# Log-distance MLP bias followed by cross-head mixing of attention scores

A Trainium2 kernel in raw Bass, and a series of changes to it. Each change is traced through the code, then its result is given.

The kernel walks eight regions of 128 query rows, holding a region in `y` with 16 heads times 8 column blocks on the partitions. GpSimd (and VectorE for some tiles) forms normalised distances in a four-slot `hidden` ring, ScalarE applies the ReLU in place, PE multiplies by `w2_blocks` into `bias`, and VectorE adds that to x. PE then mixes heads per column with block-diagonal `mats` into `main`, which ScalarE copies to `mixed`. During the next region's stage it mixes per row, and VectorE adds that to `mixed` before SP stores it. Counting semaphores such as `hidden_used`, `y_ready`, `main_ready` and `main_taken` order the engines, and in the first region `x_last` and `mixed` also serve as scratch for building the mixing matrices.

## The reference

~~~python
import numpy as np
import jax
import jax.numpy as jnp
def _softmax(x, axis=-1):
    return jax.nn.softmax(x, axis=axis)
def _gelu(x):
    return jax.nn.gelu(x, approximate=True)
def _silu(x):
    return jax.nn.silu(x)
def _sigmoid(x):
    return jax.nn.sigmoid(x)
def _layernorm(x, axis=-1, eps=1e-05):
    m = jnp.mean(x, axis=axis, keepdims=True)
    v = jnp.var(x, axis=axis, keepdims=True)
    return (x - m) / jnp.sqrt(v + eps)
def _scatter_add(tgt, idx, src, axis=0):
    return tgt.at[idx].add(src)
def _segment_sum(src, seg, n):
    return jax.ops.segment_sum(src, seg, n)
kernel_name = 'mk_conv_seq_d2_conv_nchw16_r2_356d16'
def setup_inputs(seed: int=0):
    np.random.seed(seed)
    _w = jnp.asarray
    def _rec_inputs():
        import jax
        import jax.numpy as jnp
        _gk = jax.random.key(seed)
        x = -7.109e-05 + 0.9999 * jax.random.normal(jax.random.fold_in(_gk, 1), (1, 16, 1024, 1024), jnp.float32)
        return x
    x = _rec_inputs()
    def _L0_conv_setup():
        import jax, jax.numpy as jnp
        import numpy as np
        EPS = 1e-06
        key = jax.random.key(seed)
        k0, k1, k2 = jax.random.split(key, 3)
        B, H, S, MW = (1, 16, 1024, 32)
        x = jax.random.normal(k0, (B, H, S, S), dtype=jnp.float32)
        W1 = jax.random.normal(k1, (1, MW), dtype=jnp.float32)
        b1 = jnp.zeros((MW,), dtype=jnp.float32)
        W2 = jax.random.normal(k2, (MW, H), dtype=jnp.float32) * (1.0 / np.sqrt(MW))
        b2 = jnp.zeros((H,), dtype=jnp.float32)
        c = jnp.float32(0.1)
        L_multiplier = jnp.float32(1.0)
        init_L = jnp.float32(512.0)
        return {'x': x, 'W1': W1, 'b1': b1, 'W2': W2, 'b2': b2, 'c': c, 'L_multiplier': L_multiplier, 'init_L': init_L}
    _L0_conv_all = _L0_conv_setup()
    _L0_conv_in = {k: v for k, v in _L0_conv_all.items() if k in ('W1', 'b1', 'W2', 'b2', 'c', 'L_multiplier', 'init_L')}
    del _L0_conv_all
    def _L1_conv_setup():
        import jax, jax.numpy as jnp
        import numpy as np
        B, N, T, S = (1, 16, 1024, 1024)
        G, I = (1, 2)
        M = N // G
        key = jax.random.key(seed)
        ks = jax.random.split(key, 8)
        return {'inputs': jax.random.normal(ks[0], (B, N, T, S), dtype=jnp.float32), 'qw1': jax.random.normal(ks[1], (B, T, G, I, M), dtype=jnp.float32) * 0.05, 'qw2': jax.random.normal(ks[2], (B, T, G, I, M), dtype=jnp.float32) * 0.05, 'kw1': jax.random.normal(ks[3], (B, S, G, I, M), dtype=jnp.float32) * 0.05, 'kw2': jax.random.normal(ks[4], (B, S, G, I, M), dtype=jnp.float32) * 0.05, 'qdd': jax.random.normal(ks[5], (B, T, G, M), dtype=jnp.float32) * 0.05, 'kdd': jax.random.normal(ks[6], (B, S, G, M), dtype=jnp.float32) * 0.05, 'w': jax.random.normal(ks[7], (G, M, M), dtype=jnp.float32) * 0.02}
    _L1_conv_all = _L1_conv_setup()
    _L1_conv_in = {k: v for k, v in _L1_conv_all.items() if k in ('qw1', 'qw2', 'kw1', 'kw2', 'qdd', 'kdd', 'w')}
    del _L1_conv_all
    return {'x': x, 'L0_conv_W1': _L0_conv_in['W1'], 'L0_conv_b1': _L0_conv_in['b1'], 'L0_conv_W2': _L0_conv_in['W2'], 'L0_conv_b2': _L0_conv_in['b2'], 'L0_conv_c': _L0_conv_in['c'], 'L0_conv_L_multiplier': _L0_conv_in['L_multiplier'], 'L0_conv_init_L': _L0_conv_in['init_L'], 'L1_conv_qw1': _L1_conv_in['qw1'], 'L1_conv_qw2': _L1_conv_in['qw2'], 'L1_conv_kw1': _L1_conv_in['kw1'], 'L1_conv_kw2': _L1_conv_in['kw2'], 'L1_conv_qdd': _L1_conv_in['qdd'], 'L1_conv_kdd': _L1_conv_in['kdd'], 'L1_conv_w': _L1_conv_in['w']}
def reference(x, L0_conv_W1, L0_conv_b1, L0_conv_W2, L0_conv_b2, L0_conv_c, L0_conv_L_multiplier, L0_conv_init_L, L1_conv_qw1, L1_conv_qw2, L1_conv_kw1, L1_conv_kw2, L1_conv_qdd, L1_conv_kdd, L1_conv_w):
    import jax
    import jax.numpy as jnp
    def _L0_conv_ref(x, W1, b1, W2, b2, c, L_multiplier, init_L):
        import jax, jax.numpy as jnp
        import numpy as np
        EPS = 1e-06
        S = x.shape[-1]
        idx = jnp.arange(S)
        rel = jnp.tril(idx[:, None] - idx[None, :]).astype(jnp.float32)
        threshold = jnp.abs(L_multiplier * init_L)
        pos = jnp.maximum(rel.max(axis=-1), threshold)[:, None]
        nd = jnp.log(jnp.abs(c * rel) + 1.0) / (jnp.log(jnp.abs(c * pos) + 1.0) + EPS)
        nd = nd.astype(x.dtype)
        h = jax.nn.relu(nd[..., None] * W1[0] + b1)
        bias = jnp.einsum('qkm,mh->qkh', h, W2) + b2
        return x + bias.transpose(2, 0, 1)[None]
    def _L1_conv_ref(inputs, qw1, qw2, kw1, kw2, qdd, kdd, w):
        import jax, jax.numpy as jnp
        import numpy as np
        B, N, T, S = (1, 16, 1024, 1024)
        G, I = (1, 2)
        M = N // G
        b, n, t, s = inputs.shape
        g, m = (w.shape[0], w.shape[1])
        x = inputs.reshape(b, g, m, t, s)
        wi = w + jnp.eye(m, dtype=w.dtype)
        ret = jnp.einsum('BGMTS,GMN->BGNTS', x, wi)
        hq = jnp.einsum('BGMTS,BTGIM->BGITS', x, qw1)
        ret = ret + jnp.einsum('BGITS,BTGIM->BGMTS', hq, qw2)
        hk = jnp.einsum('BGMTS,BSGIM->BGITS', x, kw1)
        ret = ret + jnp.einsum('BGITS,BSGIM->BGMTS', hk, kw2)
        ret = ret + jnp.einsum('BGMTS,BTGM->BGMTS', x, qdd)
        ret = ret + jnp.einsum('BGMTS,BSGM->BGMTS', x, kdd)
        return ret.reshape(b, n, t, s)
    def _gn(v, G=8, eps=1e-05):
        B_, C_, H_, W_ = v.shape
        g = v.reshape(B_, G, C_ // G, H_, W_)
        m = jnp.mean(g, axis=(2, 3, 4), keepdims=True)
        s = jnp.var(g, axis=(2, 3, 4), keepdims=True)
        return ((g - m) / jnp.sqrt(s + eps)).reshape(v.shape)
    def _ln_c(v, eps=1e-06):
        m = jnp.mean(v, axis=1, keepdims=True)
        s = jnp.var(v, axis=1, keepdims=True)
        return (v - m) / jnp.sqrt(s + eps)
    def _ln_t(v, eps=1e-05):
        m = jnp.mean(v, axis=-1, keepdims=True)
        s = jnp.var(v, axis=-1, keepdims=True)
        return (v - m) / jnp.sqrt(s + eps)
    def _to_tokens(v):
        B_, C_, H_, W_ = v.shape
        return v.reshape(B_, C_, H_ * W_).transpose(0, 2, 1)
    def _from_tokens(t, like):
        B_, C_, H_, W_ = like.shape
        return t.transpose(0, 2, 1).reshape(B_, C_, H_, W_)
    x = _L0_conv_ref(x, L0_conv_W1, L0_conv_b1, L0_conv_W2, L0_conv_b2, L0_conv_c, L0_conv_L_multiplier, L0_conv_init_L)
    x = _L1_conv_ref(x, L1_conv_qw1, L1_conv_qw2, L1_conv_kw1, L1_conv_kw2, L1_conv_qdd, L1_conv_kdd, L1_conv_w)
    return x
_drawn_inputs = setup_inputs
def setup_inputs(seed=0):
    import zlib
    import numpy as np
    out = dict(_drawn_inputs(seed))
    spreads = {'L0_conv_b1': (0.0, 0.1), 'L0_conv_b2': (0.0, 0.1)}
    factors = {'L1_conv_qw1': 4.033, 'L1_conv_qw2': 4.011, 'L1_conv_kw1': 3.98, 'L1_conv_kw2': 3.996}
    for name, (base, spread) in spreads.items():
        noise = np.random.default_rng([zlib.crc32(name.encode()), seed]).standard_normal(out[name].shape)
        drawn = base * np.exp(spread * noise) if base else spread * noise
        out[name] = jnp.asarray(drawn.astype(out[name].dtype))
    for name, factor in factors.items():
        out[name] = (out[name] * factor).astype(out[name].dtype)
    return out
~~~

## The kernel

This version passes the check below.

~~~python
import concourse.bass as bass
from concourse import mybir
F32 = mybir.dt.float32
ALU = mybir.AluOpType
ACT = mybir.ActivationFunctionType
P = 128
H = 16
S = 1024
BLOCKS = P // H
W = S // BLOCKS
REGIONS = S // W
HID = 32
SLOTS = P // HID
ROWS = 8
COLS = ROWS * W
BANK = 512
CHUNK = 32
CHUNKS = W // CHUNK
LAG = CHUNK // ROWS
CATCH_UP = (8, 10, 12, 15)
RING = 4
PAIRS = CHUNK // (2 * ROWS)
TILES = W // ROWS
HALF = REGIONS // 2
SETUP_TILES = 2
TABLE = S + W - 1
DMA = 16
PER_CHUNK = BLOCKS * DMA
EPS = 1e-6
def build(nc, x, W1, b1, W2, b2, c, L_mult, init_L, qw1, qw2, kw1, kw2, qdd, kdd, w, out):
    a_mats = nc.dram_tensor("a_mats", (REGIONS, CHUNKS, H, H * CHUNK), F32, kind="Internal").ap()
    b_mats = nc.dram_tensor("b_mats", (BLOCKS, CHUNKS, H, H * CHUNK), F32, kind="Internal").ap()
    from contextlib import ExitStack
    with ExitStack() as ctx:
        def sb(name, shape):
            return ctx.enter_context(nc.sbuf_tensor(name, shape, F32))
        def sem(name):
            return ctx.enter_context(nc.semaphore(name))
        y = sb("y", [P, W, W])
        mixed = sb("mixed", [P, W, W])
        mats = sb("mats", [P, 2, P, CHUNK])
        x_last = sb("x_last", [P, CHUNK, W])
        hidden = sb("hidden", [P, RING, COLS])
        log_table = sb("log_table", [P, TABLE])
        row_scale = sb("row_scale", [P, S])
        w2_blocks = sb("w2_blocks", [P, 2, P])
        ident = sb("ident", [P, P])
        w1_col = sb("w1_col", [P, 1])
        b1_col = sb("b1_col", [P, 1])
        b2_col = sb("b2_col", [P, 2])
        relu_b1 = sb("relu_b1", [P, 1])
        zero_col = sb("zero_col", [P, 1])
        slot_col = sb("slot_col", [P, 1])
        c_col = sb("c_col", [P, 1])
        thr_col = sb("thr_col", [P, 3])
        a_inputs = sb("a_inputs", [P, 896])
        spare_b = mixed[:].rearrange("p t s -> p (t s)")
        spare_a = x_last[:].rearrange("p t s -> p (t s)")
        comp = {"a": spare_a[:, 0:2048], "b": spare_b[:, 0:2048]}
        term = {"a": spare_a[:, 2048:4096], "b": spare_b[:, 2048:4096]}
        turned = {"a": term["a"], "b": spare_b[:, 4096:6144]}
        first = {"a": a_inputs[:, 0:256], "b": spare_b[:, 6144:6400]}
        second = {"a": a_inputs[:, 256:512], "b": spare_b[:, 6400:6656]}
        diag = {"a": a_inputs[:, 512:640], "b": spare_b[:, 6656:6784]}
        w_eye = a_inputs[:, 640:896]
        main = ctx.enter_context(nc.psum_tensor("main", [P, 2, COLS], F32))
        bias = ctx.enter_context(nc.psum_tensor("bias", [P, 2, COLS], F32))
        weights_in = {"a": sem("weights_in_a"), "b": sem("weights_in_b")}
        consts_in = sem("consts_in")
        w2_in = sem("w2_in")
        w1_in = sem("w1_in")
        b2_in = sem("b2_in")
        zeroed = sem("zeroed")
        mats_zeroed = sem("mats_zeroed")
        indices_made = sem("indices_made")
        ident_made = sem("ident_made")
        dve_step = sem("dve_step")
        logs_wanted = sem("logs_wanted")
        logs_made = sem("logs_made")
        tables_made = sem("tables_made")
        comp_made = sem("comp_made")
        a_transposed = sem("a_transposed")
        a_turned = sem("a_turned")
        b_mats_out = sem("b_mats_out")
        a_mats_out = sem("a_mats_out")
        relu_b1_made = sem("relu_b1_made")
        const_bias_made = sem("const_bias_made")
        const_bias_read = sem("const_bias_read")
        x_in = [sem(f"x_in{i}") for i in range(CHUNKS)]
        mats_in = [sem(f"mats_in{i}") for i in range(2)]
        nd_ready = sem("nd_ready")
        nd_dve_ready = sem("nd_dve_ready")
        hidden_ready = sem("hidden_ready")
        hidden_used = sem("hidden_used")
        y_ready = sem("y_ready")
        main_ready = sem("main_ready")
        main_taken = sem("main_taken")
        out_done = sem("out_done")
        def region_tiles(k, T):
            return k * TILES + T
        def hidden_index(k, T, g, groups):
            if groups == 1:
                return k * TILES + T
            return (k - HALF) * (2 * TILES) + (HALF * TILES + g) + T * 2
        def hidden_slot(p, half, g, groups):
            return p * 2 + half if groups == 1 else 2 * half + g
        def nd_by_dve(T_half, g, groups):
            return groups == 2 and T_half == 1 and g == 1
        def nd_index(k, pair_of_tiles, T_half, g, groups):
            if groups == 1:
                return k * TILES + pair_of_tiles * 2 + T_half
            if nd_by_dve(T_half, g, groups):
                return (k - HALF) * (TILES // 2) + pair_of_tiles
            return (k - HALF) * (3 * TILES // 2) + pair_of_tiles * 3 + (HALF * TILES + 2 * T_half + g)
        def make_nd(eng, dst, t0, g):
            logs = log_table[:, bass.ds(t0 - SLOTS * W * g, ROWS)]
            scales = row_scale[:, bass.ds(t0, ROWS)]
            return eng.tensor_tensor(dst.rearrange("p (j s) -> p j s", j=ROWS),
                                     bass.AP(logs.tensor, logs.offset, [list(logs.ap[0]), [1, ROWS], [1, W]]),
                                     bass.AP(scales.tensor, scales.offset, [list(scales.ap[0]), [1, ROWS], [0, W]]),
                                     ALU.mult)
        def b_tile(k, T):
            return k * (2 * TILES) + (SETUP_TILES + T)
        def a_tile(k, T):
            return k * (2 * TILES) + (SETUP_TILES + TILES + T)
        def b_chunk(k, cc):
            return k * (2 * CHUNKS) + cc
        def a_chunk(k, cc):
            return k * (2 * CHUNKS) + (CHUNKS + cc)
        def tiles_before(chunk):
            return chunk * (2 * PAIRS) + SETUP_TILES
        def ring_use(chunk_of, k, cc):
            return k * CHUNKS + (chunk_of(0, cc) // 2 + 1)
        def wait(eng, semaphore, count):
            if not (isinstance(count, int) and count <= 0):
                eng.wait_ge(semaphore, count)
        def each_pair(eng, body, unrolled=False):
            if unrolled:
                for p in range(PAIRS):
                    body(p)
            else:
                with eng.Fori(0, PAIRS) as p:
                    body(p)
        def stages(eng, stage):
            stage(0, mix_a=False, groups=1)
            with eng.Fori(1, HALF) as k:
                stage(k, mix_a=True, groups=1)
            with eng.Fori(HALF, REGIONS) as k:
                stage(k, mix_a=True, groups=2)
            stage(REGIONS, mix_a=True, groups=0)
        def stage_steps(mix_a, groups):
            if not mix_a:
                return [(None, [T]) for T in range(TILES)]
            if not groups:
                return [(T, []) for T in range(TILES)]
            steps, done = [], 0
            for T in range(TILES):
                upto = T - LAG if T < TILES - len(CATCH_UP) else CATCH_UP[T - TILES + len(CATCH_UP)]
                steps.append((T, list(range(done, upto + 1))))
                done = max(done, upto + 1)
            return steps
        def rows(tile, first_row, n):
            return tile[:, bass.ds(first_row, n), :].rearrange("p t s -> p (t s)")
        def slot_of(ring, slot):
            return ring[:, bass.ds(slot, 1), :].rearrange("p o c -> p (o c)")
        block = ctx.enter_context(nc.Block())
        @block.sync
        def _(sp):
            def load_compact(part, v1, v2, vd):
                for dst, src in ((first[part], v1), (second[part], v2)):
                    sp.dma_start(dst.rearrange("p (b i) -> p b i", b=BLOCKS),
                                 src.rearrange("o (b p) g i m -> p (o b) (g i m)", p=P)).then_inc(weights_in[part], DMA)
                sp.dma_start(diag[part].rearrange("p (b m) -> p b m", b=BLOCKS),
                             vd.rearrange("o (b p) g m -> p (o b) (g m)", p=P)).then_inc(weights_in[part], DMA)
            def load_biases():
                for q in range(SLOTS):
                    part = slice(HID * q, HID * (q + 1))
                    sp.dma_start(w1_col[part, :], W1.rearrange("o m -> m o")).then_inc(w1_in, DMA)
                    sp.dma_start(b1_col[part, :], b1.rearrange("(m o) -> m o", o=1)).then_inc(w1_in, DMA)
            sp.dma_start(c_col[:], c.partition_broadcast(P)).then_inc(consts_in, DMA)
            sp.dma_start(thr_col[:, 0:1], L_mult.partition_broadcast(P)).then_inc(consts_in, DMA)
            sp.dma_start(thr_col[:, 1:2], init_L.partition_broadcast(P)).then_inc(consts_in, DMA)
            load_compact("b", kw1, kw2, kdd)
            load_biases()
            def load_x(k, cc):
                into = x_last[:] if cc == CHUNKS - 1 else y[:, cc * CHUNK:(cc + 1) * CHUNK, :]
                for b in range(BLOCKS):
                    sp.dma_start(into[H * b:H * (b + 1)],
                                 x[0, :, bass.ds(k * W + cc * CHUNK, CHUNK), b * W:(b + 1) * W]).then_inc(x_in[cc], DMA)
            def store(k, cc):
                sp.wait_ge(main_taken, tiles_before(a_chunk(k, cc) + 1))
                for b in range(BLOCKS):
                    sp.dma_start(out[0, :, bass.ds(k * W + cc * CHUNK, CHUNK), b * W:(b + 1) * W],
                                 mixed[H * b:H * (b + 1), cc * CHUNK:(cc + 1) * CHUNK, :]).then_inc(out_done, DMA)
            def load_mats(chunk_of, k, cc):
                wait(sp, main_ready, tiles_before(chunk_of(k, cc) - 1))
                slot = cc % 2
                for b in range(BLOCKS):
                    dst = mats[H * b:H * (b + 1), slot, H * b:H * (b + 1), :].rearrange("p n e -> p (n e)")
                    if chunk_of is b_chunk:
                        src = b_mats[b, cc]
                    else:
                        src = a_mats[bass.ds(k, 1), cc].rearrange("o m f -> (o m) f")
                    sp.dma_start(dst, src).then_inc(mats_in[slot], DMA)
            def save_mats(part, mat, taken, done):
                for half in range(2):
                    sp.wait_ge(taken, half + 1)
                    src = turned[part][:, half * COLS:(half + 1) * COLS].rearrange("p (j e) -> p j e", e=CHUNK)
                    dst = mat[:, :, half * (H // 2):(half + 1) * (H // 2), :].rearrange(
                        "b j m (n e) -> (m n) (b j) e", e=CHUNK)
                    sp.dma_start(dst, src).then_inc(done, DMA)
            def stage(k, mix_a, groups):
                if mix_a:
                    if groups:
                        sp.wait_ge(y_ready, region_tiles(k, 0))
                        load_x(k, CHUNKS - 1)
                    load_mats(a_chunk, k - 1, 0)
                    load_mats(a_chunk, k - 1, 1)
                else:
                    load_x(k, 0)
                    sp.wait_ge(zeroed, 2)
                    for q in range(SLOTS):
                        sp.dma_start(bass.AP(w2_blocks, HID * q * 2 * P + H * q, [[2 * P, HID], [P + P // 2, 2], [1, H]]),
                                     bass.AP(W2.tensor, W2.offset, [[H, HID], [0, 2], [1, H]])).then_inc(w2_in, DMA)
                    load_compact("a", qw1, qw2, qdd)
                    sp.dma_start(w_eye, w.rearrange("g m n -> g (m n)").partition_broadcast(P))\
                        .then_inc(weights_in["a"], DMA)
                    for b in range(BLOCKS):
                        sp.dma_start(b2_col[H * b:H * (b + 1), 0:1], b2.rearrange("(h o) -> h o", o=1)).then_inc(b2_in, DMA)
                    for cc in range(1, CHUNKS):
                        load_x(k, cc)
                    save_mats("b", b_mats, main_taken, b_mats_out)
                    sp.wait_ge(b_mats_out, 2 * DMA)
                    sp.wait_ge(mats_zeroed, 2)
                for cc in range(CHUNKS):
                    if mix_a:
                        if groups and cc < CHUNKS - 1:
                            sp.wait_ge(main_ready, tiles_before(a_chunk(k - 1, cc) + 1))
                            load_x(k, cc)
                        if cc + 2 < CHUNKS:
                            load_mats(a_chunk, k - 1, cc + 2)
                        elif groups:
                            load_mats(b_chunk, k, cc + 2 - CHUNKS)
                        store(k - 1, cc)
                    elif cc < 2:
                        load_mats(b_chunk, k, cc)
                if groups:
                    load_mats(b_chunk, k, 2)
                    if not mix_a:
                        save_mats("a", a_mats, a_turned, a_mats_out)
                    load_mats(b_chunk, k, 3)
                if not mix_a:
                    sp.wait_ge(a_mats_out, 2 * DMA)
            stages(sp, stage)
            sp.wait_ge(out_done, REGIONS * CHUNKS * PER_CHUNK)
        @block.gpsimd
        def _(pool):
            nc.gpsimd.iota(log_table[:], pattern=[[1, TABLE]], base=-(W - 1), channel_multiplier=0,
                           allow_small_or_imprecise_dtypes=True).then_inc(indices_made, 1)
            pool.wait_ge(indices_made, 1)
            for q in range(SLOTS):
                nc.gpsimd.iota(slot_col[HID * q:HID * (q + 1), :], pattern=[[1, 1]], base=W * q,
                               channel_multiplier=0, allow_small_or_imprecise_dtypes=True).then_inc(indices_made, 1)
            pool.wait_ge(indices_made, SLOTS + 1)
            nc.gpsimd.memset(ident[:], 0.0).then_inc(ident_made, 1)
            pool.wait_ge(ident_made, 1)
            nc.gpsimd.affine_select(out=ident[:], in_=ident[:], compare_op=ALU.not_equal, fill=1.0, base=0,
                                    pattern=[[-1, P]], channel_multiplier=1).then_inc(ident_made, 1)
            pool.wait_ge(ident_made, 2)
            pool.wait_ge(tables_made, 1)
            pool.wait_ge(logs_made, 2)
            def stage(k, mix_a, groups):
                if not groups:
                    return
                for cc in range(CHUNKS):
                    def pair(p):
                        for half in range(2):
                            T = p * 2 + (2 * PAIRS * cc + half)
                            for g in range(groups):
                                if nd_by_dve(half, g, groups):
                                    continue
                                wait(pool, hidden_used, hidden_index(k, T, g, groups) - (RING - 1))
                                make_nd(pool, slot_of(hidden, hidden_slot(p, half, g, groups)), k * W + T * ROWS, g)\
                                    .then_inc(nd_ready, 1)
                    each_pair(pool, pair, unrolled=(not mix_a and cc == 0))
            stages(pool, stage)
        @block.scalar
        def _(act):
            def zero_mats(slot):
                part = mats[:, slot].rearrange("p n e -> p (n e)")
                nc.scalar.activation(part, zero_col[:].to_broadcast([P, P * CHUNK]), ACT.Copy).then_inc(mats_zeroed, 1)
            act.wait_ge(zeroed, 1)
            zero_mats(0)
            act.wait_ge(logs_wanted, 1)
            nc.scalar.activation(row_scale[:], row_scale[:], ACT.Ln, bias=1.0, scale=c_col[:, 0:1]).then_inc(logs_made, 1)
            act.wait_ge(logs_wanted, 2)
            nc.scalar.activation(log_table[:], log_table[:], ACT.Ln, bias=1.0, scale=c_col[:, 0:1]).then_inc(logs_made, 1)
            act.wait_ge(w1_in, 2 * SLOTS * DMA)
            nc.scalar.activation(relu_b1[:], b1_col[:], ACT.Relu).then_inc(relu_b1_made, 1)
            zero_mats(1)
            def stage(k, mix_a, groups):
                if not groups:
                    return
                for cc in range(CHUNKS):
                    def pair(p):
                        for half in range(2):
                            T = p * 2 + (2 * PAIRS * cc + half)
                            for g in range(groups):
                                made = nd_index(k, p + PAIRS * cc, half, g, groups)
                                act.wait_ge(nd_dve_ready if nd_by_dve(half, g, groups) else nd_ready, made + 1)
                                tile = slot_of(hidden, hidden_slot(p, half, g, groups))
                                nc.scalar.activation(tile, tile, ACT.Relu, bias=b1_col[:, 0:1],
                                                     scale=w1_col[:, 0:1]).then_inc(hidden_ready, 1)
                    each_pair(act, pair, unrolled=(not mix_a and cc == 0))
                    if not mix_a and cc == 0:
                        for half in range(2):
                            act.wait_ge(main_ready, half + 1)
                            nc.scalar.activation(turned["b"][:, half * COLS:(half + 1) * COLS], slot_of(main, half),
                                                 ACT.Copy).then_inc(main_taken, 1)
                if mix_a:
                    act.wait_ge(out_done, k * (CHUNKS * PER_CHUNK))
                else:
                    act.wait_ge(b_mats_out, 2 * DMA)
                with act.Fori(0, TILES // 2) as p:
                    for half in range(2):
                        T = p * 2 + half
                        act.wait_ge(main_ready, b_tile(k, T) + 1)
                        nc.scalar.activation(mixed[:, :, bass.ds(T * ROWS, ROWS)],
                                             slot_of(main, half).rearrange("p (s t) -> p t s", s=ROWS),
                                             ACT.Copy).then_inc(main_taken, 1)
            stages(act, stage)
        @block.vector
        def _(dve):
            steps = [0]
            def step(instruction):
                steps[0] += 1
                instruction.then_inc(dve_step, 1)
                dve.wait_ge(dve_step, steps[0])
            def absolute(ap):
                return dve.scalar_tensor_tensor(out=ap, in0=ap, scalar=-1.0, in1=ap, op0=ALU.mult, op1=ALU.max)
            dve.memset(zero_col[:], 0.0).then_inc(zeroed, 1)
            dve.memset(w2_blocks[:], 0.0).then_inc(zeroed, 1)
            dve.wait_ge(consts_in, 3 * DMA)
            step(absolute(c_col[:]))
            step(dve.tensor_tensor(thr_col[:, 2:3], thr_col[:, 0:1], thr_col[:, 1:2], ALU.mult))
            step(absolute(thr_col[:, 2:3]))
            dve.wait_ge(indices_made, SLOTS + 1)
            step(dve.tensor_scalar(row_scale[:], log_table[:, W - 1:], thr_col[:, 2:3], None, ALU.max))
            dve.sem_inc(logs_wanted, 1)
            dve.tensor_scalar(log_table[:], log_table[:], slot_col[:, 0:1], 0.0, ALU.subtract, ALU.max)\
               .then_inc(logs_wanted, 1)
            def square(ap):
                return ap.rearrange("p (b m n) -> p b m n", b=BLOCKS, m=H)
            def rank_one(part, i, dst):
                shape = [P, BLOCKS, H, H]
                u = first[part].rearrange("p (b i m) -> p b i m", b=BLOCKS, i=2)[:, :, i, :]
                v = second[part].rearrange("p (b i m) -> p b i m", b=BLOCKS, i=2)[:, :, i, :]
                return dve.tensor_tensor(square(dst), u.unsqueeze(3).to_broadcast(shape),
                                         v.unsqueeze(2).to_broadcast(shape), ALU.mult)
            def diagonal(ap, blocks):
                return bass.AP(ap.tensor, ap.offset, [list(ap.ap[0]), [H * H, blocks], [H + 1, H]])
            def compact(part):
                dve.wait_ge(weights_in[part], DMA * (3 + (part == "a")))
                if part == "a":
                    eye = diagonal(w_eye, 1)
                    step(dve.tensor_scalar(eye, eye, 1.0, None, ALU.add))
                rank_one(part, 0, comp[part])
                step(rank_one(part, 1, term[part]))
                step(dve.tensor_tensor(comp[part], comp[part], term[part], ALU.add))
                if part == "a":
                    whole = comp[part].rearrange("p (b f) -> p b f", b=BLOCKS)
                    step(dve.tensor_tensor(whole, whole, w_eye.unsqueeze(1).to_broadcast([P, BLOCKS, H * H]), ALU.add))
                on = diagonal(comp[part], BLOCKS)
                dve.tensor_tensor(on, on, diag[part].rearrange("p (b m) -> p b m", b=BLOCKS), ALU.add)\
                   .then_inc(comp_made, 1)
            dve.wait_ge(logs_made, 1)
            step(dve.tensor_scalar(row_scale[:], row_scale[:], EPS, None, ALU.add))
            dve.reciprocal(row_scale[:], row_scale[:]).then_inc(tables_made, 1)
            compact("b")
            dve.wait_ge(b2_in, BLOCKS * DMA)
            step(dve.tensor_copy(b2_col[:, 1:2], b2_col[:, 0:1]))
            dve.wait_ge(const_bias_made, 1)
            dve.tensor_tensor(b2_col[P // 2:, 1:2], b2_col[P // 2:, 0:1], bias[P // 2:, 1, 0:1], ALU.add)\
               .then_inc(const_bias_read, 1)
            dve.wait_ge(const_bias_read, 1)
            def finish_tile(k, T, half):
                dve.wait_ge(main_taken, b_tile(k, TILES - 1) + 1)
                dve.wait_ge(main_ready, a_tile(k, T) + 1)
                dve.tensor_tensor(rows(mixed, T * ROWS, ROWS), slot_of(main, half), rows(mixed, T * ROWS, ROWS),
                                  ALU.add).then_inc(main_taken, 1)
            def add_bias(k, cc, T, half, groups):
                dve.wait_ge(x_in[cc], k * PER_CHUNK + PER_CHUNK)
                dve.wait_ge(hidden_used, hidden_index(k, T, groups - 1, groups) + 1)
                falling = bass.AP(bias, half * COLS + W - 1, [[2 * COLS, P], [W, ROWS], [-1, W]])
                y_rows = y[:, bass.ds(T * ROWS, ROWS), :]
                x_rows = x_last[:, bass.ds(T * ROWS - cc * CHUNK, ROWS), :] if cc == CHUNKS - 1 else y_rows
                dve.scalar_tensor_tensor(out=y_rows, in0=falling, scalar=b2_col[:, 2 - groups:3 - groups], in1=x_rows,
                                         op0=ALU.add, op1=ALU.add).then_inc(y_ready, 1)
            def stage(k, mix_a, groups):
                for a, biases in stage_steps(mix_a, groups):
                    for T in biases:
                        if groups == 2 and T % 2 == 0:
                            n = hidden_index(k, T + 1, 1, groups)
                            dve.wait_ge(hidden_used, n - (RING - 1))
                            make_nd(dve, hidden[:, 3, :], k * W + (T + 1) * ROWS, 1).then_inc(nd_dve_ready, 1)
                    if a is not None:
                        finish_tile(k - 1, a, a % 2)
                    for T in biases:
                        add_bias(k, T // (2 * PAIRS), T, T % 2, groups)
                if not mix_a:
                    compact("a")
                    for half in range(2):
                        dve.wait_ge(a_transposed, half + 1)
                        dve.tensor_copy(turned["a"][:, half * COLS:(half + 1) * COLS], slot_of(bias, half))\
                           .then_inc(a_turned, 1)
            stages(dve, stage)
        @block.tensor
        def _(pe):
            def transposes(part, psum, ready):
                pe.wait_ge(comp_made, 1 + (part == "a"))
                for half in range(2):
                    for b in range(BLOCKS):
                        at = (2 * b + half) * P
                        mm = pe.transpose(psum[:, half, b * P:(b + 1) * P], comp[part][:, at:at + P], ident[:])
                    mm.then_inc(ready, 1)
            pe.wait_ge(ident_made, 2)
            transposes("b", main, main_ready)
            pe.wait_ge(w2_in, SLOTS * DMA)
            pe.wait_ge(relu_b1_made, 1)
            for g in range(2):
                mm = pe.matmul(bias[:, 1, 0:1], w2_blocks[:, g, :], relu_b1[:, 0:1], start=(g == 0), stop=(g == 1))
            mm.then_inc(const_bias_made, 1)
            pe.wait_ge(const_bias_read, 1)
            def a_rows(k, cc, T, half, first_row):
                pe.wait_ge(main_taken, a_tile(k, T) - 1)
                for j in range(ROWS):
                    mm = pe.matmul(main[:, half, j * W:(j + 1) * W],
                                   mats[:, cc % 2, :, first_row + j], y[:, T * ROWS + j, :], start=True, stop=True)
                mm.then_inc(main_ready, 1)
            def bias_tile(k, T, groups):
                half, p = T % 2, T % (2 * PAIRS) // 2
                wait(pe, y_ready, region_tiles(k, T) - 1)
                pe.wait_ge(hidden_ready, hidden_index(k, T, groups - 1, groups) + 1)
                for at in range(0, COLS, BANK):
                    for g in range(groups):
                        part = slice(0, P) if groups == 1 else slice(P // 2 * g, P // 2 * (g + 1))
                        mm = pe.matmul(bias[part, half, at:at + BANK], w2_blocks[:, g, part],
                                       hidden[:, hidden_slot(p, half, g, groups), at:at + BANK],
                                       start=True, stop=True)
                        if at == COLS - BANK:
                            mm.then_inc(hidden_used, 1)
            def stage(k, mix_a, groups):
                for a, biases in stage_steps(mix_a, groups):
                    if a is not None:
                        cc = a // (2 * PAIRS)
                        if a % (2 * PAIRS) == 0:
                            pe.wait_ge(mats_in[cc % 2], ring_use(a_chunk, k - 1, cc) * PER_CHUNK)
                        a_rows(k - 1, cc, a, a % 2, a * ROWS - cc * CHUNK)
                    for T in biases:
                        bias_tile(k, T, groups)
                if not groups:
                    return
                pe.wait_ge(y_ready, region_tiles(k, TILES))
                for cc in range(CHUNKS):
                    pe.wait_ge(mats_in[cc % 2], ring_use(b_chunk, k, cc) * PER_CHUNK)
                    def columns(p):
                        for half in range(2):
                            T = p * 2 + (2 * PAIRS * cc + half)
                            pe.wait_ge(main_taken, b_tile(k, T) - 1)
                            for j in range(ROWS):
                                at = p * (2 * ROWS) + (half * ROWS + j)
                                mm = pe.matmul(main[:, half, j * W:(j + 1) * W], mats[:, cc % 2, :, at],
                                               y[:, :, cc * CHUNK + at],
                                               start=True, stop=True)
                            mm.then_inc(main_ready, 1)
                    each_pair(pe, columns, unrolled=True)
                    if not mix_a and cc == 1:
                        transposes("a", bias, a_transposed)
            stages(pe, stage)
_INS = ["x", "L0_conv_W1", "L0_conv_b1", "L0_conv_W2", "L0_conv_b2", "L0_conv_c", "L0_conv_L_multiplier",
        "L0_conv_init_L", "L1_conv_qw1", "L1_conv_qw2", "L1_conv_kw1", "L1_conv_kw2", "L1_conv_qdd", "L1_conv_kdd",
        "L1_conv_w"]
def kernel(**inputs):
    import numpy as np
    import concourse.bacc as bacc
    from concourse.bass_utils import run_bass_kernel_spmd
    nc = bacc.Bacc("TRN2", target_bir_lowering=False, num_devices=1)
    arrays, args = {}, []
    for name in _INS:
        a = np.ascontiguousarray(inputs[name])
        if a.ndim < 2 and a.size == 1:
            a = a.reshape(1, 1)
        arrays[f"in_{name}"] = a
        args.append(nc.dram_tensor(f"in_{name}", a.shape, mybir.dt.from_np(a.dtype), kind="ExternalInput").ap())
    result = nc.dram_tensor("out_mixed", (1, H, S, S), F32, kind="ExternalOutput").ap()
    build(nc, *args, result)
    r = run_bass_kernel_spmd(nc, [arrays], core_ids=[0])
    return r.results[0]["out_mixed"]
~~~

## The check

Each version is built for the chip and then run in the instruction-level simulator with its race detector on. The run must end, and the outputs must be finite and agree with the reference within bounds. A version can fail by a data race (a PSUM bank conflict among them), a semaphore race, a deadlock, NaN or inf, wrong values, a read of memory that it has not written, or a refusal by the build. The simulator fills memory that was never written with NaN and refuses most reads of bytes that still belong to an earlier tile.

## Change 1, to the kernel above

~~~diff
--- before.py
+++ after.py
@@ -17,7 +17,7 @@
 CHUNK = 32
 CHUNKS = W // CHUNK
 LAG = CHUNK // ROWS
-CATCH_UP = (8, 10, 12, 15)
+CATCH_UP = (8, 9, 11, 13)
 RING = 4
 PAIRS = CHUNK // (2 * ROWS)
 TILES = W // ROWS
@@ -93,6 +93,7 @@
         hidden_ready = sem("hidden_ready")
         hidden_used = sem("hidden_used")
         y_ready = sem("y_ready")
+        y_const_ready = sem("y_const_ready")
         main_ready = sem("main_ready")
         main_taken = sem("main_taken")
         out_done = sem("out_done")
@@ -158,7 +159,9 @@
                 upto = T - LAG if T < TILES - len(CATCH_UP) else CATCH_UP[T - TILES + len(CATCH_UP)]
                 steps.append((T, list(range(done, upto + 1))))
                 done = max(done, upto + 1)
+            steps += [(None, [T]) for T in range(done, TILES)]
             return steps
+        low_half, high_half = slice(0, P // 2), slice(P // 2, P)
         def rows(tile, first_row, n):
             return tile[:, bass.ds(first_row, n), :].rearrange("p t s -> p (t s)")
         def slot_of(ring, slot):
@@ -212,6 +215,7 @@
             def stage(k, mix_a, groups):
                 if mix_a:
                     if groups:
+                        sp.wait_ge(y_const_ready, k * CHUNKS if groups == 1 else HALF * CHUNKS)
                         sp.wait_ge(y_ready, region_tiles(k, 0))
                         load_x(k, CHUNKS - 1)
                     load_mats(a_chunk, k - 1, 0)
@@ -317,6 +321,15 @@
                             act.wait_ge(main_ready, half + 1)
                             nc.scalar.activation(turned["b"][:, half * COLS:(half + 1) * COLS], slot_of(main, half),
                                                  ACT.Copy).then_inc(main_taken, 1)
+                        act.wait_ge(const_bias_read, 1)
+                    if groups == 1:
+                        act.wait_ge(x_in[cc], k * PER_CHUNK + PER_CHUNK)
+                        if mix_a:
+                            act.wait_ge(main_ready, tiles_before(a_chunk(k - 1, cc) + 1))
+                        chunk = y[high_half, cc * CHUNK:(cc + 1) * CHUNK, :]
+                        x_chunk = x_last[high_half] if cc == CHUNKS - 1 else chunk
+                        nc.scalar.activation(chunk, x_chunk, ACT.Identity, bias=b2_col[high_half, 1:2])\
+                            .then_inc(y_const_ready, 1)
                 if mix_a:
                     act.wait_ge(out_done, k * (CHUNKS * PER_CHUNK))
                 else:
@@ -388,14 +401,25 @@
                 dve.wait_ge(main_ready, a_tile(k, T) + 1)
                 dve.tensor_tensor(rows(mixed, T * ROWS, ROWS), slot_of(main, half), rows(mixed, T * ROWS, ROWS),
                                   ALU.add).then_inc(main_taken, 1)
+            def falling(half, first_col, first_partition, partitions, n_rows):
+                return bass.AP(bias, first_partition * 2 * COLS + half * COLS + first_col + W - 1,
+                               [[2 * COLS, partitions], [W, n_rows], [-1, W]])
             def add_bias(k, cc, T, half, groups):
                 dve.wait_ge(x_in[cc], k * PER_CHUNK + PER_CHUNK)
                 dve.wait_ge(hidden_used, hidden_index(k, T, groups - 1, groups) + 1)
-                falling = bass.AP(bias, half * COLS + W - 1, [[2 * COLS, P], [W, ROWS], [-1, W]])
-                y_rows = y[:, bass.ds(T * ROWS, ROWS), :]
-                x_rows = x_last[:, bass.ds(T * ROWS - cc * CHUNK, ROWS), :] if cc == CHUNKS - 1 else y_rows
-                dve.scalar_tensor_tensor(out=y_rows, in0=falling, scalar=b2_col[:, 2 - groups:3 - groups], in1=x_rows,
-                                         op0=ALU.add, op1=ALU.add).then_inc(y_ready, 1)
+                x_of, first = (x_last, T * ROWS - cc * CHUNK) if cc == CHUNKS - 1 else (y, T * ROWS)
+                if groups == 2:
+                    dve.scalar_tensor_tensor(out=y[:, T * ROWS:(T + 1) * ROWS, :], in0=falling(half, 0, 0, P, ROWS),
+                                             scalar=b2_col[:, 0:1], in1=x_of[:, first:first + ROWS, :],
+                                             op0=ALU.add, op1=ALU.add).then_inc(y_ready, 1)
+                    return
+                for n in range(2):
+                    top = n * (ROWS // 2)
+                    add = dve.scalar_tensor_tensor(
+                        out=y[low_half, T * ROWS + top:T * ROWS + top + ROWS // 2, :],
+                        in0=falling(half, n * BANK, n * (P // 2), P // 2, ROWS // 2), scalar=b2_col[low_half, 0:1],
+                        in1=x_of[low_half, first + top:first + top + ROWS // 2, :], op0=ALU.add, op1=ALU.add)
+                add.then_inc(y_ready, 1)
             def stage(k, mix_a, groups):
                 for a, biases in stage_steps(mix_a, groups):
                     for T in biases:
@@ -408,6 +432,7 @@
                     for T in biases:
                         add_bias(k, T // (2 * PAIRS), T, T % 2, groups)
                 if not mix_a:
+                    dve.wait_ge(y_const_ready, CHUNKS)
                     compact("a")
                     for half in range(2):
                         dve.wait_ge(a_transposed, half + 1)
@@ -443,8 +468,8 @@
                 pe.wait_ge(hidden_ready, hidden_index(k, T, groups - 1, groups) + 1)
                 for at in range(0, COLS, BANK):
                     for g in range(groups):
-                        part = slice(0, P) if groups == 1 else slice(P // 2 * g, P // 2 * (g + 1))
-                        mm = pe.matmul(bias[part, half, at:at + BANK], w2_blocks[:, g, part],
+                        into = low_half if (g if groups == 2 else at // BANK) == 0 else high_half
+                        mm = pe.matmul(bias[into, half, at:at + BANK], w2_blocks[:, g, P // 2 * g:P // 2 * (g + 1)],
                                        hidden[:, hidden_slot(p, half, g, groups), at:at + BANK],
                                        start=True, stop=True)
                         if at == COLS - BANK:
@@ -461,6 +486,8 @@
                 if not groups:
                     return
                 pe.wait_ge(y_ready, region_tiles(k, TILES))
+                if groups == 1:
+                    pe.wait_ge(y_const_ready, k * CHUNKS + CHUNKS)
                 for cc in range(CHUNKS):
                     pe.wait_ge(mats_in[cc % 2], ring_use(b_chunk, k, cc) * PER_CHUNK)
                     def columns(p):
~~~

For one-group regions, the change puts the two column banks of `bias` in opposite partition halves and has ScalarE add the constant to the high half under a new `y_const_ready`; in regions 1 to 7, it also stretches the bias schedule. Two things are to be checked: whether ScalarE overwrites `y[high_half]` only after every `a_rows` read of that chunk, and whether ScalarE's new waits close no cycle with `hidden_ready` and `bias_tile`.

ScalarE's `ACT.Identity` writes rows 32cc to 32cc+31 of `y[high_half]`. In regions 1 to 3 the last earlier readers are `a_rows` tiles 4cc to 4cc+3. `tiles_before(a_chunk(k - 1, cc) + 1)` is 32(k-1)+22+4cc, while `a_tile` of the fourth tile, counted from zero, is 32(k-1)+21+4cc. The wait covers that tile, and the Trainium skill's page "TensorE: Matmul & The Clock Gate" has matmuls completing in program order. Region 0 has no `a_rows`.

ScalarE now stops after ReLUs 3, 7, 11 and 15 for the `a_rows` tiles of those numbers. PE issues step T's `a_rows` ahead of its bias tiles: 0 at step 4 through 9 at step 13, then 10 and 11 at 14. So those `a_rows` stand behind bias tiles through none, 2, 6 and 11, whose ReLUs precede each stop. `RING` frees ReLU 15's slot after bias 11, at step 14. SP loads the x behind `x_in[cc]` after, at most, those `a_rows` and VectorE's `finish_tile` of tiles below 4cc, which stand behind adds of tiles below 4cc-5. PE waits on `y_const_ready` after its bias tiles, VectorE after its adds. `const_bias_read` needs only ScalarE work issued before its stages, so no circle closes.

Verdict: it passes the check.

Result: the version passed the check.

## Change 2, on top of change 1

~~~diff
--- before.py
+++ after.py
@@ -215,8 +215,7 @@
             def stage(k, mix_a, groups):
                 if mix_a:
                     if groups:
-                        sp.wait_ge(y_const_ready, k * CHUNKS if groups == 1 else HALF * CHUNKS)
-                        sp.wait_ge(y_ready, region_tiles(k, 0))
+                        sp.wait_ge(main_ready, b_tile(k - 1, 0) + 1)
                         load_x(k, CHUNKS - 1)
                     load_mats(a_chunk, k - 1, 0)
                     load_mats(a_chunk, k - 1, 1)
~~~

The change replaces the sync queue's waits on `y_const_ready` and `y_ready` before `load_x(k, CHUNKS - 1)` with one wait on `main_ready` for the previous region's first column tile. Two things are to be checked: whether that `main_ready` count implies that ScalarE has finished reading `x_last[high_half]`, and whether it implies that `add_bias` has finished reading `x_last[low_half]`.

ScalarE reads `x_last[high_half]` at `cc == CHUNKS - 1`, in the fourth `y_const_ready` increment of a one-group region. `b_tile(k - 1, 0) + 1` is 32(k-1)+3. Only PE raises `main_ready`: two setup increments and 32 per earlier region give 32(k-1)+2, so the count needs the first `columns` tile of region k-1. PE issues that tile behind `pe.wait_ge(y_const_ready, k * CHUNKS + CHUNKS)`, which is 4k for region k-1, so the ScalarE reads are over. For k of 5 to 7, region k-1 has two groups and ScalarE does not read `x_last`.

`add_bias` reads `x_last` for tiles 12 to 15 and raises `y_ready` once per tile, on the second add in one-group regions; VectorE's strict FIFO covers the first. `pe.wait_ge(y_ready, region_tiles(k, TILES))`, 16k for region k-1, also precedes `columns`. For k = 1 SP has already waited for `a_mats_out`, which covers `turned["a"]`. The new wait cannot block, because `load_mats(b_chunk, k, 3)` one stage earlier waited for 32(k-1)+10.

Verdict: it passes the check.

Result: the version passed the check.

## Change 3, on top of change 1

~~~diff
--- before.py
+++ after.py
@@ -432,7 +432,6 @@
                     for T in biases:
                         add_bias(k, T // (2 * PAIRS), T, T % 2, groups)
                 if not mix_a:
-                    dve.wait_ge(y_const_ready, CHUNKS)
                     compact("a")
                     for half in range(2):
                         dve.wait_ge(a_transposed, half + 1)
~~~

The change removes VectorE's wait on `y_const_ready` before `compact("a")` in the first region. Two things are to be checked: whether ScalarE's last read of `x_last[high_half]` is ordered before `compact("a")` writes `comp["a"]` and `term["a"]` there, and whether VectorE's own `add_bias` reads of `x_last[low_half]` are over by then.

`spare_a` is `x_last`, so `comp["a"]` covers its rows 0 to 15 and `term["a"]` rows 16 to 31, on all 128 partitions. ScalarE's last reader in region 0 is the `ACT.Identity` at `cc == CHUNKS - 1`, issued after the ReLU of tile 15. VectorE's last `add_bias` waited for `hidden_used` of 16, which leads back through `hidden_ready` of 16 to that ReLU and no further. `x_in[3]` only says that x landed. Inside `compact("a")` VectorE waits for `weights_in["a"]` at 64 and its own `dve_step`. None of these follows the `ACT.Identity`, so `rank_one(part, 0, comp[part])` can write `x_last` partitions 64 to 127 while ScalarE is still reading them.

VectorE's own reads of `x_last[low_half]`, tiles 12 to 15, are earlier in its queue. The Trainium skill's page "PSUM — Partial Sum Buffer" calls that queue strict FIFO, and the `step` on `eye` must complete before `rank_one` issues. The low half is safe. The high half is a data race that can put outer products into `y` in place of x.

Verdict: it fails with a data race.

Result: the version failed with a data race.

~~~text
RaceCondition: Single-core race (core 0)
WRITE(x_last) without proper synchronization with prior op READ(x_last) which is Activation instruction #27, but this WRITE is only synchronized with Activation instructions through #26.
Prior Instruction I-2100 : ACT Activation wait:S[x_in3]>=128 out=[dt.float32@y_set+1060864:[[16384, 64], [1, 4096]]] in=[dt.float32@x_last_set+262144:[[4096, 64], [1, 4096]], dt.float32@b2_col_set+129:[[2, 64], [1, 1]], 1, 0] func=ActivationFunctionType.Identity  update:S[y_const_ready]++1
Current Instruction I-2677 : DVE TensorTensor wait:S[dve_step]>=9 out=[dt.float32@x_last_set:[[4096, 128], [1, 2048]]] in=[dt.float32@a_inputs_set:[[896, 128], [32, 8], [1, 16], [0, 16]], dt.float32@a_inputs_set+256:[[896, 128], [32, 8], [0, 16], [1, 16]]] op=AluOpType.mult 
~~~
